# A change to a kernel

A Trainium2 kernel in Tile for eight cores. Each change is traced through the code before it is run; then its result is given, and at the end why.

## The inputs

From the reference program:

~~~python
kernel_name = 'mk_conv_preact_d2_conv_nchw384_c98793'
~~~

The reference program's inputs, by name, type and shape, before any split over the cores:

~~~text
x: bfloat16 [2, 384, 128, 128]
L0_conv_w_qkv: bfloat16 [1152, 384]
L0_conv_w_dw: bfloat16 [1152, 1, 3, 3]
L0_conv_w_proj: bfloat16 [384, 384]
L0_conv_temperature: bfloat16 [8, 1, 1]
L0_conv_a1: bfloat16 [1]
L0_conv_a2: bfloat16 [1]
L0_conv_a3: bfloat16 [1]
L0_conv_a4: bfloat16 [1]
L1_conv_fft_filter: bfloat16 [384, 8, 5]
L1_conv_w_in: bfloat16 [384, 384]
L1_conv_w_dw: bfloat16 [384, 1, 3, 3]
L1_conv_w_out: bfloat16 [384, 192]
~~~

## The kernel

This version passes the check below. Lines that stand in the diff are not repeated here, as marked.

~~~python
import numpy as np
from concourse import mybir, bass
from concourse.libnrt import PhysicalAddress, get_dma_mask_from_physical, logical_to_physical_core_id
from concourse.kernels.custom_comms.operand import DstId, remote_transfer
BF = mybir.dt.bfloat16
F32 = mybir.dt.float32
AF = mybir.ActivationFunctionType
OP = mybir.AluOpType
AX = mybir.AxisListType
GROUPS = [list(range(8))]
def input_shard_spec():
    return {}
def _consts():
    c = np.arange(384)
    g = (c[:, None] // 12 == c[None, :] // 12).astype(np.float32) / 48.0
    gm = g.reshape(3, 128, 384).transpose(1, 0, 2).copy()
    percore = np.zeros((8, 128, 4), np.float32)
    for r in range(8):
        percore[r, :, 0] = r // 4
        percore[r, :, 1] = 0.0 if r % 4 == 0 else 1.0
        percore[r, :, 2] = 0.0 if r % 4 == 3 else 1.0
    basis = []
    for v in (0, 4):
        for u in (0, 4):
            basis.append((u, v, 0, 64.0))
        for u in (1, 2, 3):
            basis += [(u, v, 0, 32.0), (u, v, 1, 32.0)]
    for v in (1, 2, 3):
        for u in range(8):
            basis += [(u, v, 0, 32.0), (u, v, 1, 32.0)]
    dft = np.zeros((128, 128), np.float32)
    sel = np.zeros((40, 128), np.float32)
    hh = np.arange(8)[:, None]
    ww = np.arange(8)[None, :]
    for i, (u, v, sn, nrm) in enumerate(basis):
        ang = 2 * np.pi * ((u * hh + v * ww) % 8) / 8
        phi = np.sin(ang) if sn else np.cos(ang)
        phi = np.where(np.abs(phi) < 1e-9, 0.0, phi)
        for pw in range(2):
            d = np.zeros((8, 16), np.float32)
            d[:, 8 * pw:8 * pw + 8] = phi
            dft[:, pw * 64 + i] = d.reshape(128)
            if v in (0, 4):
                sel[u * 5 + v, pw * 64 + i] += 0.5 / nrm
                sel[((8 - u) % 8) * 5 + v, pw * 64 + i] += 0.5 / nrm
            else:
                sel[u * 5 + v, pw * 64 + i] = 1.0 / nrm
    return gm, percore, dft, np.ascontiguousarray(dft.T), sel
def kernel(tc, ins, outs):
    nc = tc.nc
    x = ins["x"]
    out = outs[0]
    V, S, G, PE = nc.vector, nc.scalar, nc.gpsimd, nc.tensor
    pid = nc.partition_id()
    gm_np, pc_np, dft_np, idft_np, sel_np = _consts()
    gm_d = nc.inline_tensor(gm_np, name="gm_tab")
# ... lines 57 to 72 stand in the diff
            return PS.tile([128, 1024], BF, name="tr", tag="mm", bufs=6)
        def sm():
            return PS.tile([128, 512], F32, name="sm", tag="sm", bufs=1)
# ... lines 76 to 82 stand in the diff
        pc = P.tile([128, 4], F32, name="pc")
        dg = P.tile([128, 27, 128], BF, name="dg")
        xo = bufA[:, 0:3 * 34 * 128].rearrange("p (k h w) -> p k h w", k=3, h=34)
        h0 = (pid % 4) * 32
        bi = pid // 4
        xrow = x[bass.ds(bi, 1), :, :, :].rearrange("b c h w -> (b c) h w").rearrange("(k p) h w -> p k h w", p=128)
        for k in range(3):
# ... lines 90 to 113 stand in the diff
        nc.sync.dma_start(out=gm[:], in_=gm_d[:, :, :])
        nc.sync.dma_start(out=xo[:, :, 0:1, :], in_=xrow[:, :, bass.ds((h0 + 127) % 128, 1), :])
        nc.sync.dma_start(out=xo[:, :, 33:34, :], in_=xrow[:, :, bass.ds((h0 + 32) % 128, 1), :])
        nc.gpsimd.dma_start(out=s_d[:, :, :].rearrange("q m c -> (q m c)").rearrange("(a b) -> a b", a=85), in_=z)
# ... lines 118 to 139 stand in the diff
            S.activation(junk, src, AF.Square, accum_out=acc[:, k, 1:2])
            S.activation(junk, src, AF.Identity, accum_out=acc[:, k, 0:1])
            for i in range(5):
                V.bn_stats(out=bn[:, k, i, :], in_=xo[:, k, 1 + 4 * i:5 + 4 * i, :].rearrange("p h w -> p (h w)"))
            V.bn_aggr(out=bno[:, k, :], in_=bn[:, k, :, :].rearrange("p a b -> p (a b)"))
        sq1 = P.tile([128, 3], F32, name="sq1")
        V.tensor_tensor(out=sq1[:], in0=bno[:, :, 0], in1=bno[:, :, 0], op=OP.mult)
        V.tensor_tensor(out=bno[:, :, 1], in0=bno[:, :, 1], in1=sq1[:], op=OP.add)
        V.tensor_scalar(out=acc[:], in0=acc[:], scalar1=1.0 / 4096, scalar2=None, op0=OP.mult)
        V.scalar_tensor_tensor(out=st1[:], in0=bno[:], scalar=2560.0 / 4096, in1=acc[:], op0=OP.mult, op1=OP.add)
        warm = P.tile([128, 1], F32, name="warm")
        V.memset(warm[:], 1.0)
        S.activation(warm[:], warm[:], AF.Sqrt)
        def finish_stats(st, tag):
            sa = P.tile([128, 8, 6], F32, name="sa" + tag)
            with tc.collective(replica_groups=GROUPS, shared_outs=[sa[:]], sems=1) as cc:
                inc = cc.remote_dma_broadcast_einops(sa[:], st[:].rearrange("p a b -> p (a b)"), remote_sem=cc.sems[0], repeat="R p f -> S p R f")
                cc.wait_inc(cc.sems[0], inc, acquire=[sa[:]])
            ss = P.tile([128, 3, 2, 3], F32, name="ss" + tag)
            V.tensor_reduce(out=ss[:].rearrange("p k s b -> p b k s")[:, 0:2], in_=sa[:].rearrange("p (b q) (k s) -> p b k s q", b=2, k=3), axis=AX.X, op=OP.add)
            d = P.tile([128, 3, 2], F32, name="d" + tag)
            V.tensor_tensor(out=d[:], in0=ss[:, :, :, 1], in1=ss[:, :, :, 0], op=OP.subtract)
            V.scalar_tensor_tensor(out=ss[:, :, :, 2], in0=d[:], scalar=pc[:, 0:1], in1=ss[:, :, :, 0], op0=OP.mult, op1=OP.add)
            q = sm()
            for k2 in range(3):
                ks = [k for k in range(3) if abs(k - k2) <= 1]
                for k in ks:
                    PE.matmul(q[:, k2 * 6:k2 * 6 + 6], lhsT=gm[:, k, k2 * 128:(k2 + 1) * 128], rhs=ss[:, k].rearrange("p s b -> p (s b)"), start=(k == ks[0]), stop=(k == ks[-1]))
            mv = P.tile([128, 3, 2, 3], F32, name="mv" + tag)
            V.tensor_copy(out=mv[:].rearrange("p k s b -> p (k s b)"), in_=q[:, 0:18])
            r = P.tile([128, 3, 3], F32, name="r" + tag)
            V.tensor_tensor(out=r[:], in0=mv[:, :, 0, :], in1=mv[:, :, 0, :], op=OP.mult)
            V.tensor_tensor(out=r[:], in0=mv[:, :, 1, :], in1=r[:], op=OP.subtract)
            V.tensor_scalar(out=r[:], in0=r[:], scalar1=0.0, scalar2=1e-5, op0=OP.max, op1=OP.add)
            S.activation(r[:], r[:], AF.Sqrt)
            mf = P.tile([128, 3, 3], F32, name="mf" + tag)
            mh = P.tile([128, 3, 3, 2], BF, name="mh" + tag)
            V.tensor_scalar(out=mf[:], in0=mv[:, :, 0, :], scalar1=-1.0, scalar2=None, op0=OP.mult)
            V.tensor_copy(out=mh[:, :, :, 0], in_=mf[:])
            V.tensor_tensor(out=mh[:, :, :, 1], in0=mf[:], in1=mh[:, :, :, 0], op=OP.subtract)
# ... lines 180 to 195 stand in the diff
                for k in range(3):
# ... lines 197 to 224 stand in the diff
        def dwconv(q, src, j, ch, taps=range(9)):
            for tt in taps:
                dy, dx = tt // 3, tt % 3
                PE.matmul(q[:], lhsT=dg[:, j * 9 + tt, :], rhs=src[:, j, 4 * ch + dy:4 * ch + dy + 4, dx:dx + 128], start=(tt == taps[0]), stop=(tt == taps[-1]))
        def v_unit_pe(u):
            ch, j = u // 3, u % 3
            q = mm()
            dwconv(q, yv, j, ch)
            S.activation(v[:, j, ch * 512:(ch + 1) * 512], q[:], AF.Copy)
        def v_unit(u):
            ch, j = u // 3, u % 3
            q = mm()
            dwconv(q, yv, j, ch, range(9 - VM))
            prev = q[:].rearrange("p (h w) -> p h w", w=128)
            for tt in range(9 - VM, 9):
                dy, dx = tt // 3, tt % 3
                if tt == 8:
                    dst = v[:, j, ch * 512:(ch + 1) * 512].rearrange("p (h w) -> p h w", w=128)
                else:
                    da = P.tile([128, 4, 128], F32, name="da", bufs=3)
# ... lines 245 to 250 stand in the diff
        temp = P.tile([48, 1], F32, name="temp")
        av_r = P.tile([48, 4], BF, name="av_r")
        av = P.tile([48, 4], F32, name="av")
        ones = P.tile([96, 96], F32, name="ones")
        G.memset(ones[:], 1.0)
        dftm = P.tile([128, 2, 128], BF, name="dftm")
# ... lines 257 to 287 stand in the diff
            wo_r = W.tile([128, 3, 192], BF, name="wo_r")
            fl_r = W.tile([128, 3, 40], BF, name="fl_r")
            dwl_r = W.tile([128, 3, 9], BF, name="dwl_r")
            dff = W.tile([128, 2, 128], F32, name="dff")
            sel = W.tile([40, 128], F32, name="sel")
            flT = W.tile([40, 384], F32, name="flT")
            fl = ins["L1_conv_fft_filter"][:, :, :].rearrange("c u v -> c (u v)")
            w1dw = ins["L1_conv_w_dw"][:, :, :, :].rearrange("c o h w -> c (o h w)")
            dq = nc.gpsimd
            dq.dma_start(out=wp_r[:], in_=ins["L0_conv_w_proj"][:, bass.ds(pid * 48, 48)].rearrange("(j p) c -> p j c", p=128))
            dq.dma_start(out=tmpr[:], in_=ins["L0_conv_temperature"][bass.ds(pid, 1), :, :].rearrange("a b c -> a (b c)").broadcast_to([48, 1]))
            for i in range(4):
                dq.dma_start(out=av_r[:, i:i + 1], in_=ins["L0_conv_a%d" % (i + 1)][:].unsqueeze(0).broadcast_to([48, 1]))
            for (j, lo, hi) in PERM:
                p0 = 64 if lo == 320 else 0
                n = hi - lo
                dq.dma_start(out=wi_r[p0:p0 + n, j, :], in_=ins["L1_conv_w_in"][lo:hi, :])
                dq.dma_start(out=fl_r[p0:p0 + n, j, :], in_=fl[lo:hi, :])
                dq.dma_start(out=dwl_r[p0:p0 + n, j, :], in_=w1dw[lo:hi, :])
# ... lines 307 to 327 stand in the diff
            t = tp([(j * 128, wp_r[:, j, :], 128, 48) for j in range(3)])
            V.tensor_copy(out=wpT[:], in_=t[0:48, 0:384])
            S.activation(warm[:], warm[:], AF.Exp)
            gs = P.tile([96, 2, 96], F32, name="gs")
            for b in range(2):
                gq = PS.tile([96, 96], F32, name="gq", tag="gq", bufs=1)
# ... lines 334 to 343 stand in the diff
            id3 = identf[0:96, 0:96].unsqueeze(1).broadcast_to([96, 2, 96])
            dd = P.tile([96, 2, 96], F32, name="dd")
            n2 = P.tile([96, 2], F32, name="n2")
            V.tensor_tensor(out=dd[:], in0=gs[:], in1=id3, op=OP.mult)
            V.tensor_reduce(out=n2[:], in_=dd[:], axis=AX.X, op=OP.add)
            V.tensor_scalar(out=n2[:], in0=n2[:], scalar1=1e-24, scalar2=None, op0=OP.max)
            S.activation(n2[:], n2[:], AF.Sqrt)
            V.reciprocal(out=n2[:], in_=n2[:])
            V.tensor_tensor(out=dd[:], in0=id3, in1=n2[:].unsqueeze(2).broadcast_to([96, 2, 96]), op=OP.mult)
            rk = sm()
            PE.matmul(rk[0:96, 0:192], lhsT=ones[:], rhs=dd[:].rearrange("p b c -> p (b c)"), start=True, stop=True)
            at = P.tile([48, 2, 48], F32, name="at")
            wk = P.tile([48, 2, 48], F32, name="wk")
            top = P.tile([48, 2, 40], F32, name="top")
            for b in range(2):
                V.scalar_tensor_tensor(out=at[:, b], in0=gs[0:48, b, 48:96], scalar=n2[0:48, b:b + 1], in1=rk[0:48, b * 96 + 48:b * 96 + 96], op0=OP.mult, op1=OP.mult)
            V.tensor_scalar(out=at[:], in0=at[:], scalar1=temp[:], scalar2=None, op0=OP.mult)
            nm = P.tile([48, 2], F32, name="nm")
            ex = P.tile([48, 2, 48], F32, name="ex")
            for rnd in range(5):
                for b in range(2):
                    cur = at if rnd == 0 else wk
                    V.max(out=top[:, b, rnd * 8:rnd * 8 + 8], in_=cur[:, b])
                    if rnd < 4:
                        V.match_replace(out=wk[:, b], in_to_replace=top[:, b, rnd * 8:rnd * 8 + 8], in_values=cur[:, b], imm_value=-3.0e38)
                if rnd == 0:
                    V.tensor_scalar(out=nm[:], in0=top[:, :, 0], scalar1=-1.0, scalar2=None, op0=OP.mult)
                    for b in range(2):
                        S.activation(ex[:, b], at[:, b], AF.Exp, bias=nm[:, b:b + 1])
            em = P.tile([48, 2, 4, 48], F32, name="em")
            sv = P.tile([48, 2, 4], F32, name="sv")
            for b in range(2):
                for i, kk_ in enumerate([24, 32, 36, 38]):
                    V.scalar_tensor_tensor(out=em[:, b, i, :], in0=at[:, b], scalar=top[:, b, kk_ - 1:kk_], in1=ex[:, b], op0=OP.is_ge, op1=OP.mult)
            V.tensor_reduce(out=sv[:], in_=em[:], axis=AX.X, op=OP.add)
            V.reciprocal(out=sv[:], in_=sv[:])
            V.tensor_tensor(out=sv[:], in0=sv[:], in1=av[:].unsqueeze(1).broadcast_to([48, 2, 4]), op=OP.mult)
            pa = P.tile([48, 2, 48], F32, name="pa")
            for b in range(2):
                V.tensor_scalar(out=pa[:, b], in0=em[:, b, 0, :], scalar1=sv[:, b, 0:1], scalar2=None, op0=OP.mult)
                for i in range(1, 4):
                    V.scalar_tensor_tensor(out=(pb[:, b, :] if i == 3 else pa[:, b]), in0=em[:, b, i, :], scalar=sv[:, b, i:i + 1], in1=pa[:, b], op0=OP.mult, op1=OP.add)
                q = sm()
                PE.matmul(q[0:48, 0:384], lhsT=pb[:, b, :], rhs=wpT[:], start=True, stop=True)
                V.tensor_copy(out=mth[:, b, :], in_=q[0:48, 0:384])
            with tc.collective(replica_groups=GROUPS, shared_outs=[mt_d.ap()], sems=1) as cc:
                inc = cc.remote_dma_broadcast_einops(mt_d.ap(), mth[:], remote_sem=cc.sems[0], repeat="R d b o -> S b (R d) o")
                cc.wait_inc(cc.sems[0], inc, acquire=[mt_d.ap()])
            while units:
                v_unit_pe(units.pop(0))
            V.tensor_copy(out=dwl[:], in_=dwl_r[:])
            V.tensor_copy(out=f00[:], in_=fl_r[:, :, 0])
            G.tensor_copy(out=dftm[:], in_=dff[:])
            for k in range(3):
                t = tp([(j * 128, wi_r[:, j, k * 128:(k + 1) * 128], 128, 128) for j in range(3)])
                S.activation(wiT[:, k, :], t[:, 0:384], AF.Copy)
            t = tp([(j * 128, wo_r[:, j, 0:128], 128, 128) for j in range(3)])
            S.activation(woT[:, 0, :], t[:, 0:384], AF.Copy)
            t = tp([(j * 128, wo_r[:, j, 128:192], 128, 64) for j in range(3)])
            S.activation(woT[0:64, 1, :], t[0:64, 0:384], AF.Copy)
            t = tp([(j * 128, fl_r[:, j, :], 128, 40) for j in range(3)])
            S.activation(flT[:], t[0:40, 0:384], AF.Copy)
            q = mm()
            PE.matmul(q[:, 0:384], lhsT=sel[:], rhs=flT[:], start=True, stop=True)
            S.activation(ftab[:], q[:, 0:384], AF.Copy)
# ... lines 409 to 420 stand in the diff
                    for k in range(3):
                        PE.matmul(q[:], lhsT=mts[:, k, j * 128:(j + 1) * 128], rhs=v[:, k, (ch // 2) * 1024:(ch // 2 + 1) * 1024].rearrange("p (h a w) -> p a h w", h=8, a=8)[:, 4 * (ch % 2):4 * (ch % 2) + 4], start=(k == 0), stop=(k == 2))
                    xs_ = x1f[:, j, ch * 512:(ch + 1) * 512]
                    V.scalar_tensor_tensor(out=xs_, in0=q[:], scalar=1.0, in1=xs_, op0=OP.mult, op1=OP.add, accum_out=a1[:, 0, j, ch:ch + 1])
                    jk = L.tile([128, 512], BF, name="jk", bufs=2)
                    if ch > 2 and (ch * 3 + j) % 3 == 2:
                        V.scalar_tensor_tensor(out=jk[:], in0=xs_, scalar=1.0, in1=xs_, op0=OP.mult, op1=OP.mult, accum_out=a1[:, 1, j, ch:ch + 1])
                    else:
                        S.activation(jk[:], xs_, AF.Square, accum_out=a1[:, 1, j, ch:ch + 1])
            st2 = P.tile([128, 3, 2], F32, name="st2")
            V.tensor_reduce(out=st2[:].rearrange("p k s -> p s k"), in_=a1[:], axis=AX.X, op=OP.add)
            V.tensor_scalar(out=st2[:], in0=st2[:], scalar1=1.0 / 4096, scalar2=None, op0=OP.mult)
            r2, mh2 = finish_stats(st2, "2")
            S.activation(warm[:], warm[:], AF.Gelu)
            wis = P.tile([128, 3, 384], F16, name="wis")
            bi_ = P.tile([128, 3], F32, name="bi_")
            scale_w(wis, wiT, r2)
            bias_cols(bi_, wis, mh2)
            V.tensor_tensor(out=bi_[:], in0=bi_[:], in1=f00[:], op=OP.mult)
# ... lines 440 to 511 stand in the diff
                    for arm in tc.SwitchCoreId([mybir.EngineType.Pool, mybir.EngineType.SP], n=128):
                        r = arm.logical % 8
                        tgt = logical_to_physical_core_id(arm.logical - r, 0, trn_type="TRN2")
                        def put(rr, src):
                            b_, hh = rr // 4, (rr % 4) * 32 + 4 * ch
                            nc.sync.dma_start(out=out[b_, :, hh:hh + 4, :].rearrange("(k p) h w -> p k (h w)", p=128), in_=src)
# ... lines 518 to 528 stand in the diff
~~~

## The check

Each version is built for the chip and then run in the instruction-level simulator with its race detector on. The run must end, and the outputs must be finite and agree with the reference within bounds. A version can fail by a data race, a semaphore race, a deadlock, NaN or inf, wrong values, a read of memory that it has not written, or a refusal by the build. The simulator fills memory that was never written with NaN and refuses most reads of bytes that still belong to an earlier tile. Tile gives a tile its slot at its first write; tiles of one tag take their slots in the order in which the code first writes them, while other ready work may be reordered; a deadlock over slots is found when the kernel is built.

## Change 1, to the kernel above

~~~diff
--- before.py
+++ after.py
@@ -57,16 +57,17 @@
     pc_d = nc.inline_tensor(pc_np, name="pc_tab")
     dft_d = nc.inline_tensor(np.stack([dft_np, idft_np], 1), name="dft_tab")
     sel_d = nc.inline_tensor(sel_np, name="sel_tab")
-    s_d = nc.dram_tensor("s_d", [4, 255, 72], BF, kind="Internal")
+    s_d = nc.dram_tensor("s_d", [6, 255, 48], BF, kind="Internal")
     mt_d = nc.dram_tensor("mt_d", [2, 384, 384], BF, kind="Internal")
     halo_d = nc.dram_tensor("halo_d", [8, 128, 768], BF, kind="Internal")
     F16 = mybir.dt.float16
-    VM = 4
+    VM = 5
     PERM = [(0, 0, 128), (1, 192, 320), (2, 128, 192), (2, 320, 384)]
     import contextlib
     with contextlib.ExitStack() as es:
         P = es.enter_context(tc.sbuf_pool(name="P", bufs=1))
-        PS = es.enter_context(tc.tile_pool(name="PS", bufs=1, space=bass.MemoryType.PSUM))
+        es1 = es.enter_context(contextlib.ExitStack())
+        PS = es1.enter_context(tc.tile_pool(name="PS", bufs=1, space=bass.MemoryType.PSUM))
         def mm():
             return PS.tile([128, 512], F32, name="mm", tag="mm", bufs=6)
         def mt(cols=1024):
@@ -76,7 +77,7 @@
         bufA = P.tile([128, 13260], BF, name="bufA")
         bufB = P.tile([128, 13260], BF, name="bufB")
         bufV = P.tile([128, 12288], BF, name="bufV")
-        bufY = P.tile([128, 12288], BF, name="bufY")
+        bufY = P.tile([128, 24576], BF, name="bufY")
         ident = P.tile([128, 128], BF, name="ident")
         identf = P.tile([128, 128], F32, name="identf")
         gm = P.tile([128, 3, 384], F32, name="gm")
@@ -90,24 +91,24 @@
             nc.sync.dma_start(out=xo[:, k, 1:33, :], in_=xrow[:, k, bass.ds(h0, 32), :])
         wq = ins["L0_conv_w_qkv"]
         wdw = ins["L0_conv_w_dw"][:, :, :, :].rearrange("c o h w -> c (o h w)")
-        wqkT = P.tile([128, 3, 96], BF, name="wqkT")
-        wvT = P.tile([128, 3, 384], BF, name="wvT")
+        wqkT = bufV[:, 5760:8064].rearrange("p (k c) -> p k c", k=3)
+        wvT = bufV[:, 8064:9216].rearrange("p (k c) -> p k c", k=3)
         wpT = P.tile([48, 384], BF, name="wpT")
         wiT = P.tile([128, 3, 384], BF, name="wiT")
         woT = P.tile([128, 2, 384], BF, name="woT")
         dwv = P.tile([128, 3, 9], F32, name="dwv")
         dwl = P.tile([128, 3, 9], F32, name="dwl")
         f00 = P.tile([128, 3], F32, name="f00")
-        wqk_r = bufY[0:96, 2688:3072]
-        wv_r = bufY[:, 1536:2688].rearrange("p (j c) -> p j c", j=3)
+        wqk_r = bufV[0:96, 0:3072].rearrange("p (h c) -> p h c", h=8)
+        wv_r = bufV[:, 3072:4224].rearrange("p (j c) -> p j c", j=3)
         dwv_r = P.tile([128, 3, 9], BF, name="dwv_r")
         V.memset(ident[:], 0.0)
         z = bufB[0:85, 0:864]
         V.memset(z, 0.0)
         G.affine_select(out=ident[:], in_=ident[:], pattern=[[-1, 128]], compare_op=OP.not_equal, fill=1.0, base=0, channel_multiplier=1)
         V.tensor_copy(out=identf[:], in_=ident[:])
-        nc.scalar.dma_start(out=wqk_r[0:48, :], in_=wq[bass.ds(pid * 48, 48), :])
-        nc.scalar.dma_start(out=wqk_r[48:96, :], in_=wq[bass.ds(pid * 48 + 384, 48), :])
+        for i in range(2):
+            nc.scalar.dma_start(out=wqk_r[48 * i:48 * i + 48], in_=wq[384 * i:384 * i + 384, :].rearrange("(h c) x -> c h x", c=48))
         nc.scalar.dma_start(out=wv_r, in_=wq[768:1152, :].rearrange("(j p) c -> p j c", p=128))
         nc.sync.dma_start(out=pc[:], in_=pc_d[bass.ds(pid, 1), :, :].rearrange("o p f -> (o p) f"))
         nc.sync.dma_start(out=dwv_r[:], in_=wdw[768:1152, :].rearrange("(j p) t -> p j t", p=128))
@@ -118,22 +119,23 @@
         with nc.allow_non_contiguous_dma(reason="tap scatter"):
             for t in range(3):
                 for half in range(2):
-                    src = wdw[bass.ds(pid * 48 + 384 * half, 48), :].rearrange("(q c) (d e) -> e q c d", q=2, e=3)[t]
-                    nc.gpsimd.dma_start(out=s_d[2 * half:2 * half + 2, 126 + t, :].rearrange("q (c d) -> q c d", d=3), in_=src)
+                    src = wdw[bass.ds(pid * 48 + 384 * half, 48), :].rearrange("(q c) (d e) -> e q c d", q=3, e=3)[t]
+                    nc.gpsimd.dma_start(out=s_d[3 * half:3 * half + 3, 126 + t, :].rearrange("q (c d) -> q c d", d=3), in_=src)
         def tp(srcs):
             t = mt()
             for (o, a, n, m) in srcs:
                 PE.transpose(t[0:m, o:o + n], a, ident[0:n, 0:n])
             return t
-        t = tp([(k * 96, wqk_r[:, k * 128:(k + 1) * 128], 96, 128) for k in range(3)])
-        V.tensor_copy(out=wqkT[:].rearrange("p a b -> p (a b)"), in_=t[:, 0:288])
+        for k in range(3):
+            t = tp([(h * 96, wqk_r[:, h, k * 128:(k + 1) * 128], 96, 128) for h in range(8)])
+            V.tensor_copy(out=wqkT[:, k, :], in_=t[:, 0:768])
         for k in range(3):
             t = tp([(j * 128, wv_r[:, j, k * 128:(k + 1) * 128], 128, 128) for j in range(3)])
             S.activation(wvT[:, k, :], t[:, 0:384], AF.Copy)
         st1 = P.tile([128, 3, 2], F32, name="st1")
         bn = P.tile([128, 3, 5, 6], F32, name="bn")
         bno = P.tile([128, 3, 2], F32, name="bno")
-        junk = bufY[:, 0:1536]
+        junk = bufV[:, 4224:5760]
         acc = P.tile([128, 3, 2], F32, name="acc")
         for k in range(3):
             src = xo[:, k, 21:33, :].rearrange("p h w -> p (h w)")
@@ -180,16 +182,26 @@
             V.reciprocal(out=r[:], in_=r[:])
             return r, mh
         r1, mh1 = finish_stats(st1, "1")
-        wqs = P.tile([128, 2, 3, 96], F16, name="wqs")
+        wqs = P.tile([128, 3, 768], F16, name="wqs")
         wvs = P.tile([128, 3, 384], F16, name="wvs")
-        bq = P.tile([128, 2, 96], F32, name="bq")
+        bq = P.tile([128, 768], F32, name="bq")
         bv = P.tile([128, 3], F32, name="bv")
-        mB = P.tile([128, 2, 3, 2, 128], BF, name="mB")
+        mB = P.tile([128, 3, 2, 128], BF, name="mB")
         def scale_w(dst, src, r):
             V.tensor_scalar(out=dst[:, 0, :], in0=src[:, 0, :], scalar1=r[:, 0, 2:3], scalar2=None, op0=OP.mult)
             S.activation(dst[:, 1, :], src[:, 1, :], AF.Copy, scale=r[:, 1, 2:3])
             V.tensor_scalar(out=dst[:, 2, :], in0=src[:, 2, :], scalar1=r[:, 2, 2:3], scalar2=None, op0=OP.mult)
+        scale_w(wqs, wqkT, r1)
+        V.tensor_copy(out=mB[:], in_=mh1[:, :, 2, :].unsqueeze(3).broadcast_to([128, 3, 2, 128]))
+        for half in range(2):
+            q = mm()
+            for k in range(3):
+                for i in range(2):
+                    PE.matmul(q[:, 0:384], lhsT=mB[:, k, i, :], rhs=wqs[:, k, half * 384:half * 384 + 384], start=(k == 0 and i == 0), stop=(k == 2 and i == 1))
+            S.activation(bq[:, half * 384:half * 384 + 384], q[:, 0:384], AF.Copy)
         scale_w(wvs, wvT, r1)
+        one = P.tile([128, 1], F32, name="one")
+        V.tensor_scalar(out=one[:], in0=r1[:, 0, 0:1], scalar1=0.0, scalar2=1.0, op0=OP.mult, op1=OP.add)
         def bias_cols(dst, ws, mh):
             q = sm()
             for j in range(3):
@@ -197,28 +209,24 @@
                     PE.matmul(q[:, 2 * j:2 * j + 2], lhsT=ws[:, k, j * 128:(j + 1) * 128], rhs=mh[:, k, 2, :], start=(k == 0), stop=(k == 2))
             V.tensor_reduce(out=dst[:], in_=q[:, 0:6].rearrange("p (j s) -> p j s", s=2), axis=AX.X, op=OP.add)
         bias_cols(bv, wvs, mh1)
-        for b in range(2):
-            for k in range(3):
-                V.tensor_scalar(out=wqs[:, b, k, :], in0=wqkT[:, k, :], scalar1=r1[:, k, b:b + 1], scalar2=None, op0=OP.mult)
-            V.tensor_copy(out=mB[:, b], in_=mh1[:, :, b, :].unsqueeze(3).broadcast_to([128, 3, 2, 128]))
-            q = sm()
-            for k in range(3):
-                for s in range(2):
-                    PE.matmul(q[:, 0:96], lhsT=mB[:, b, k, s, :], rhs=wqs[:, b, k, :], start=(k == 0 and s == 0), stop=(k == 2 and s == 1))
-            V.tensor_copy(out=bq[:, b, :], in_=q[:, 0:96])
+        ysh = bufY[:].rearrange("p (r q n) -> p r q n", r=8, q=4)
+        with tc.sbuf_pool(name="X", bufs=1) as X, tc.collective(replica_groups=GROUPS, shared_outs=[ysh], sems=1) as cc:
+            inc = 0
+            for ck in range(4):
+                snd = X.tile([128, 8, 8, 96], BF, name="snd", bufs=2)
+                for row in range(8):
+                    for half in range(2):
+                        q = mm()
+                        for k in range(3):
+                            PE.matmul(q[:, 0:384], lhsT=xo[:, k, 1 + 8 * ck + row, :], rhs=wqs[:, k, half * 384:half * 384 + 384], start=(k == 0), stop=(k == 2))
+                        V.tensor_tensor(out=snd[:, 4 * half:4 * half + 4, row, :], in0=q[:, 0:384].rearrange("p (r c) -> p r c", r=4), in1=bq[:, half * 384:half * 384 + 384].rearrange("p (r c) -> p r c", r=4), op=OP.add)
+                inc += cc.remote_dma_broadcast_einops(ysh[:, :, ck, :], snd[:].rearrange("p s h c -> p s (h c)"), remote_sem=cc.sems[0], rearrange="R p S n -> S p R n")
+            cc.wait_inc(cc.sems[0], inc, acquire=[ysh])
         yv = bufB[:].rearrange("p (k h w) -> p k h w", k=3, h=34)
         v = bufV[:].rearrange("p (k n) -> p k n", k=3)
         G.memset(yv[:, :, :, 0:1], 0.0)
         G.memset(yv[:, :, :, 129:130], 0.0)
-        for (r0, n) in [(0, 2)] + [(2 + 4 * i, 4) for i in range(8)]:
-            for j in range(3):
-                q = mm()
-                for k in range(3):
-                    PE.matmul(q[:, 0:n * 128], lhsT=wvs[:, k, j * 128:(j + 1) * 128], rhs=xo[:, k, r0:r0 + n, :].rearrange("p h w -> p (h w)"), start=(k == 0), stop=(k == 2))
-                S.activation(yv[:, j, r0:r0 + n, 1:129], q[:, 0:n * 128].rearrange("p (h w) -> p h w", w=128), AF.Identity, bias=bv[:, j:j + 1])
-        G.tensor_scalar(out=yv[:, :, 0, :], in0=yv[:, :, 0, :], scalar1=pc[:, 1:2], scalar2=None, op0=OP.mult)
-        G.tensor_scalar(out=yv[:, :, 33, :], in0=yv[:, :, 33, :], scalar1=pc[:, 2:3], scalar2=None, op0=OP.mult)
-        V.tensor_copy(out=dwv[:], in_=dwv_r[:])
+        V.tensor_scalar(out=dwv[:], in0=dwv_r[:], scalar1=one[:], scalar2=None, op0=OP.mult)
         for j in range(3):
             for tt in range(9):
                 G.tensor_scalar(out=dg[:, j * 9 + tt, :], in0=ident[:], scalar1=dwv[:, j, tt:tt + 1], scalar2=None, op0=OP.mult)
@@ -245,6 +253,19 @@
                     dst = da[:]
                 V.scalar_tensor_tensor(out=dst, in0=yv[:, j, 4 * ch + dy:4 * ch + dy + 4, dx:dx + 128], scalar=dwv[:, j, tt:tt + 1], in1=prev, op0=OP.mult, op1=OP.add)
                 prev = dst
+        units = list(range(24))
+        for g, (r0, n) in enumerate([(0, 2)] + [(2 + 4 * i, 4) for i in range(8)]):
+            for j in range(3):
+                q = mm()
+                for k in range(3):
+                    PE.matmul(q[:, 0:n * 128], lhsT=wvs[:, k, j * 128:(j + 1) * 128], rhs=xo[:, k, r0:r0 + n, :].rearrange("p h w -> p (h w)"), start=(k == 0), stop=(k == 2))
+                S.activation(yv[:, j, r0:r0 + n, 1:129], q[:, 0:n * 128].rearrange("p (h w) -> p h w", w=128), AF.Identity, bias=bv[:, j:j + 1])
+            if g == 0:
+                G.tensor_scalar(out=yv[:, :, 0, :], in0=yv[:, :, 0, :], scalar1=pc[:, 1:2], scalar2=None, op0=OP.mult)
+            if g == 8:
+                G.tensor_scalar(out=yv[:, :, 33, :], in0=yv[:, :, 33, :], scalar1=pc[:, 2:3], scalar2=None, op0=OP.mult)
+            if g >= 2:
+                v_unit(units.pop(0))
         pb = P.tile([48, 2, 48], BF, name="pb")
         mth = P.tile([48, 2, 384], BF, name="mth")
         tmpr = P.tile([48, 1], BF, name="tmpr")
@@ -257,31 +278,12 @@
         ftab = P.tile([128, 384], F32, name="ftab")
         with tc.sbuf_pool(name="Q", bufs=1) as Q, contextlib.ExitStack() as es2:
             def t_load(qd):
-                T = Q.tile([128, 128, 72], BF, name="T", bufs=2)
+                T = Q.tile([128, 128, 48], BF, name="T", bufs=2)
                 sap = s_d[:, :, :]
-                nc.sync.dma_start(out=T[:].rearrange("p a b -> p (a b)"), in_=bass.AP(sap.tensor, qd * 255 * 72, [[72, 128], [1, 128 * 72]]))
+                nc.sync.dma_start(out=T[:].rearrange("p a b -> p (a b)"), in_=bass.AP(sap.tensor, qd * 255 * 48, [[48, 128], [1, 128 * 48]]))
                 return T
-            yqs = [bufA[:, 0:12288].rearrange("p (h c) -> p h c", c=96), bufY[:].rearrange("p (h c) -> p h c", c=96)]
-            units = list(range(24))
-            Ts = []
-            with tc.sbuf_pool(name="X", bufs=1) as X:
-                for b in (1, 0):
-                    yq = yqs[b]
-                    for i in range(16):
-                        xs = X.tile([128, 3, 1024], BF, name="xs", bufs=3)
-                        nc.sync.dma_start(out=xs[:], in_=x[b, :, 8 * i:8 * i + 8, :].rearrange("(k p) h w -> p k (h w)", p=128))
-                        if (b, i) in ((1, 8), (0, 2)):
-                            Ts.append(t_load(len(Ts)))
-                        for half in range(2):
-                            q = mm()
-                            for rr in range(4):
-                                row = half * 4 + rr
-                                for k in range(3):
-                                    PE.matmul(q[:, rr * 96:(rr + 1) * 96], lhsT=xs[:, k, row * 128:(row + 1) * 128], rhs=wqs[:, b, k, :], start=(k == 0), stop=(k == 2))
-                            hh = 8 * i + 4 * half
-                            V.tensor_tensor(out=yq[:, hh:hh + 4, :], in0=q[:, 0:384].rearrange("p (r c) -> p r c", r=4), in1=bq[:, b, :].unsqueeze(1).broadcast_to([128, 4, 96]), op=OP.add)
-                        if i % 2 == 1 and len(units) > 6:
-                            v_unit(units.pop(0))
+            yqs = [bufY[:, b * 12288:(b + 1) * 12288].rearrange("p (h c) -> p h c", c=96) for b in range(2)]
+            Ts = [t_load(0), t_load(1)]
             W = es2.enter_context(tc.sbuf_pool(name="W", bufs=1))
             wp_r = W.tile([128, 3, 48], BF, name="wp_r")
             wi_r = W.tile([128, 3, 384], BF, name="wi_r")
@@ -307,21 +309,25 @@
             dq.dma_start(out=wo_r[:], in_=ins["L1_conv_w_out"][:, :].rearrange("(j p) c -> p j c", p=128))
             dq.dma_start(out=dff[:], in_=dft_d[:, :, :])
             dq.dma_start(out=sel[:], in_=sel_d[:, :])
-            for qd in range(4):
+            cnt = 0
+            for qd in range(6):
                 T = Ts[qd]
-                for b in (1, 0):
+                for b in range(2):
                     yq = yqs[b]
-                    for c4 in range(6):
+                    for c4 in range(4):
                         q = mm()
                         for cc_ in range(4):
                             c = c4 * 4 + cc_
-                            cg = qd * 24 + c
+                            cg = qd * 16 + c
                             o = cc_ * 128
                             PE.matmul(q[:, o:o + 128], lhsT=T[:, :, 3 * c + 1], rhs=yq[:, :, cg], start=True, stop=False)
                             PE.matmul(q[:, o + 1:o + 128], lhsT=T[:, :, 3 * c], rhs=yq[:, 0:127, cg], start=False, stop=False)
                             PE.matmul(q[:, o:o + 127], lhsT=T[:, :, 3 * c + 2], rhs=yq[:, 1:128, cg], start=False, stop=True)
-                        S.activation(yq[:, :, qd * 24 + c4 * 4:qd * 24 + c4 * 4 + 4].rearrange("p h c -> p c h"), q[:].rearrange("p (c h) -> p c h", c=4), AF.Copy)
-                if qd < 2:
+                        S.activation(yq[:, :, qd * 16 + c4 * 4:qd * 16 + c4 * 4 + 4].rearrange("p h c -> p c h"), q[:].rearrange("p (c h) -> p c h", c=4), AF.Copy)
+                        cnt += 1
+                        if cnt % 4 == 2 and len(units) > 4:
+                            v_unit(units.pop(0))
+                if qd < 4:
                     Ts.append(t_load(qd + 2))
             V.tensor_copy(out=temp[:], in_=tmpr[:])
             V.tensor_copy(out=av[:], in_=av_r[:])
@@ -334,10 +340,8 @@
                 for h in range(128):
                     PE.matmul(gq[:], lhsT=yqs[b][:, h, :], rhs=yqs[b][:, h, :], start=(h == 0), stop=(h == 127))
                 V.tensor_copy(out=gs[:, b, :], in_=gq[:])
-            xr = bufY[:].rearrange("p (k h w) -> p k h w", k=3, h=32)
-            for k in range(3):
-                nc.sync.dma_start(out=xr[:, k], in_=xrow[:, k, bass.ds(h0, 32), :])
-            x1 = bufA[:, 0:12288].rearrange("p (k r a h w) -> p k r a h w", k=3, r=4, a=8, h=8)
+            xr = xo[:, :, 1:33, :]
+            x1 = bufY[:, 0:12288].rearrange("p (k r a h w) -> p k r a h w", k=3, r=4, a=8, h=8)
             for pr in range(4):
                 for k in range(3):
                     G.tensor_copy(out=x1[:, k, pr], in_=xr[:, k, 8 * pr:8 * pr + 8, :].rearrange("p h (a w) -> p a h w", a=8))
@@ -409,12 +413,12 @@
             for j in range(3):
                 for tt in range(9):
                     G.tensor_scalar(out=dg[:, j * 9 + tt, :], in0=ident[:], scalar1=dwl[:, j, tt:tt + 1], scalar2=None, op0=OP.mult)
-        with tc.sbuf_pool(name="L", bufs=1) as L:
-            mts = L.tile([128, 3, 384], BF, name="mts")
+        with tc.sbuf_pool(name="L", bufs=1) as L, contextlib.ExitStack() as es3:
+            mts = P.tile([128, 3, 384], BF, name="mts")
             nc.sync.dma_start(out=mts[:], in_=mt_d[bass.ds(bi, 1), :, :].rearrange("b c o -> (b c) o").rearrange("(k p) o -> p k o", p=128))
             S.activation(warm[:], warm[:], AF.Sqrt)
             a1 = P.tile([128, 2, 3, 8], F32, name="a1")
-            x1f = bufA[:, 0:12288].rearrange("p (k n) -> p k n", k=3)
+            x1f = bufY[:, 0:12288].rearrange("p (k n) -> p k n", k=3)
             for ch in range(8):
                 for j in range(3):
                     q = mm()
@@ -440,72 +444,77 @@
             f = bufB[:].rearrange("p (k h w) -> p k h w", k=3, h=34)
             G.memset(f[:, :, :, 0:1], 0.0)
             G.memset(f[:, :, :, 129:130], 0.0)
-            def front(pr):
-                for half in range(2):
-                    qf = [mm() for _ in range(3)]
-                    for a in range(4):
-                        pcx = half * 4 + a
-                        q = PS.tile([128, 512], F32, name="q1", tag="mm", bufs=6)
+            es1.close()
+            PL = es3.enter_context(tc.tile_pool(name="PL", bufs=1, space=bass.MemoryType.PSUM))
+            def bank(tag):
+                return PL.tile([128, 512], F32, name=tag, tag=tag, bufs=2)
+            def front(prs):
+                pairs = [(pr, a) for pr in prs for a in range(8)]
+                tpxs, sps = {}, {}
+                for tick in range(len(pairs) + 8):
+                    if tick < len(pairs):
+                        pr, a = pairs[tick]
+                        q = bank("q1")
                         for k in range(3):
-                            PE.matmul(q[:, 0:384], lhsT=x1[:, k, pr, pcx].rearrange("p h w -> p (h w)"), rhs=wis[:, k, :], start=(k == 0), stop=(k == 2))
-                        tpx = L.tile([128, 384], BF, name="tpx", bufs=3)
+                            PE.matmul(q[:, 0:384], lhsT=x1[:, k, pr, a].rearrange("p h w -> p (h w)"), rhs=wis[:, k, :], start=(k == 0), stop=(k == 2))
+                        tpx = L.tile([128, 384], BF, name="tpx", bufs=4)
                         S.activation(tpx[:], q[:, 0:384], AF.Copy)
-                        q2 = mm()
-                        PE.matmul(q2[:, 0:384], lhsT=dftm[:, 0, :], rhs=tpx[:], start=True, stop=True)
-                        sp = L.tile([128, 384], BF, name="sp", bufs=3)
+                        tpxs[tick] = tpx
+                    p = tick - 2
+                    if 0 <= p < len(pairs):
+                        q2 = bank("q2")
+                        PE.matmul(q2[:, 0:384], lhsT=dftm[:, 0, :], rhs=tpxs.pop(p)[:], start=True, stop=True)
+                        sp = L.tile([128, 384], BF, name="sp", bufs=8)
                         V.tensor_tensor(out=sp[:], in0=q2[:, 0:384], in1=ftab[:], op=OP.mult)
-                        for j in range(3):
-                            PE.matmul(qf[j][:, a * 128:(a + 1) * 128], lhsT=sp[:, j * 128:(j + 1) * 128], rhs=dftm[:, 1, :], start=True, stop=True)
-                    for j in range(3):
+                        sps[p] = sp
+                    h, j = divmod(tick - 7, 4)
+                    if 0 <= h < len(pairs) // 4 and j < 3:
+                        qf = bank("qf")
+                        for a in range(4):
+                            PE.matmul(qf[:, a * 128:(a + 1) * 128], lhsT=sps[4 * h + a][:, j * 128:(j + 1) * 128], rhs=dftm[:, 1, :], start=True, stop=True)
+                        pr, half = pairs[4 * h][0], h % 2
                         dst = f[:, j, 1 + 8 * pr:9 + 8 * pr, 1 + 64 * half:65 + 64 * half].rearrange("p h (a w) -> p a h w", a=4)
-                        src = qf[j][:].rearrange("p (a h w) -> p a h w", a=4, h=8)
+                        src = qf[:].rearrange("p (a h w) -> p a h w", a=4, h=8)
                         if j % 2 == 0:
                             S.activation(dst, src, AF.Identity, bias=bi_[:, j:j + 1])
                         else:
                             V.tensor_scalar(out=dst, in0=src, scalar1=bi_[:, j:j + 1], scalar2=None, op0=OP.add)
-            def halo():
-                hb = P.tile([128, 3, 2, 128], BF, name="hb")
-                G.tensor_copy(out=hb[:, :, 0, :], in_=f[:, :, 1, 1:129])
-                G.tensor_copy(out=hb[:, :, 1, :], in_=f[:, :, 32, 1:129])
+                    yield
+            hb = L.tile([128, 3, 2, 128], BF, name="hb")
+            hr = L.tile([128, 3, 2, 128], BF, name="hr")
+            hv = halo_d[:, :, :].rearrange("r p (k s w) -> r p k s w", k=3, s=2)
+            def halo_send():
+                V.tensor_copy(out=hb[:, :, 0, :], in_=f[:, :, 1, 1:129])
+                V.tensor_copy(out=hb[:, :, 1, :], in_=f[:, :, 32, 1:129])
                 with tc.collective(replica_groups=GROUPS, shared_outs=[halo_d.ap()], sems=1) as cc:
                     inc = cc.remote_dma_broadcast_einops(halo_d.ap(), hb[:].rearrange("p k r w -> p (k r w)"), remote_sem=cc.sems[0], repeat="R p f -> S R p f")
                     cc.wait_inc(cc.sems[0], inc, acquire=[halo_d.ap()])
-                hr = P.tile([128, 3, 2, 128], BF, name="hr")
-                hv = halo_d[:, :, :].rearrange("r p (k s w) -> r p k s w", k=3, s=2)
-                nc.sync.dma_start(out=hr[:, :, 0, :], in_=hv[bass.ds((pid + 7) % 8, 1), :, :, 1, :].rearrange("r p k w -> (r p) k w"))
-                nc.sync.dma_start(out=hr[:, :, 1, :], in_=hv[bass.ds((pid + 1) % 8, 1), :, :, 0, :].rearrange("r p k w -> (r p) k w"))
-                G.tensor_scalar(out=f[:, :, 0, 1:129], in0=hr[:, :, 0, :], scalar1=pc[:, 1:2], scalar2=None, op0=OP.mult)
-                G.tensor_scalar(out=f[:, :, 33, 1:129], in0=hr[:, :, 1, :], scalar1=pc[:, 2:3], scalar2=None, op0=OP.mult)
-            front(0)
-            front(1)
-            rb3 = L.tile([128, 12288], BF, name="rb3")
-            rbs = [t_[:].rearrange("p (r n) -> p r n", r=8) for t_ in (bufV, bufY, rb3)]
+                nc.scalar.dma_start(out=hr[:, :, 0, :], in_=hv[bass.ds((pid + 7) % 8, 1), :, :, 1, :].rearrange("r p k w -> (r p) k w"))
+                nc.scalar.dma_start(out=hr[:, :, 1, :], in_=hv[bass.ds((pid + 1) % 8, 1), :, :, 0, :].rearrange("r p k w -> (r p) k w"))
+            def halo_take():
+                V.tensor_scalar(out=f[:, :, 0, 1:129], in0=hr[:, :, 0, :], scalar1=pc[:, 1:2], scalar2=None, op0=OP.mult)
+                V.tensor_scalar(out=f[:, :, 33, 1:129], in0=hr[:, :, 1, :], scalar1=pc[:, 2:3], scalar2=None, op0=OP.mult)
+            for _ in front([0, 1]):
+                pass
+            rbs = [t_.rearrange("p (r n) -> p r n", r=8) for t_ in (bufV[:], bufY[:, 12288:24576], bufA[:, 0:12288])]
             order = [1, 2, 3, 4, 5, 6, 0, 7]
-            for n, ch in enumerate(order):
-                if ch == 2:
-                    front(2)
-                if ch == 3:
-                    front(3)
-                    halo()
-                g0 = L.tile([128, 512], BF, name="g0", bufs=2)
-                g1 = L.tile([64, 512], BF, name="g1", bufs=2)
+            rest = front([2, 3])
+            g0s, g1s, obs = {}, {}, {}
+            def advance(k):
+                for _ in range(k):
+                    next(rest, None)
+            def dwc(j, ch):
+                q = bank("dw")
+                dwconv(q, f, j, ch)
+                return q
+            def piece_out(n):
+                ch = order[n]
                 ob = L.tile([128, 3, 512], BF, name="ob", bufs=2)
-                ge = L.tile([128, 512], BF, name="ge", bufs=2)
-                ge1 = L.tile([64, 512], BF, name="ge1", bufs=2)
-                qa = mm()
-                dwconv(qa, f, 0, ch)
-                qb = mm()
-                dwconv(qb, f, 1, ch)
-                qc = mm()
-                dwconv(qc, f, 2, ch)
-                S.activation(ge[:], qa[:], AF.Gelu)
-                V.tensor_tensor(out=g0[:], in0=qb[:], in1=ge[:], op=OP.mult)
-                S.activation(ge1[:], qc[0:64, :], AF.Gelu)
-                V.tensor_tensor(out=g1[:], in0=qc[64:128, :], in1=ge1[:], op=OP.mult)
+                obs[n] = ob
                 for j in range(3):
-                    q = mm()
-                    PE.matmul(q[:], lhsT=woT[:, 0, j * 128:(j + 1) * 128], rhs=g0[:], start=True, stop=False)
-                    PE.matmul(q[:], lhsT=woT[0:64, 1, j * 128:(j + 1) * 128], rhs=g1[:], start=False, stop=True)
+                    q = bank("dw")
+                    PE.matmul(q[:], lhsT=woT[:, 0, j * 128:(j + 1) * 128], rhs=g0s[n][:], start=True, stop=False)
+                    PE.matmul(q[:], lhsT=woT[0:64, 1, j * 128:(j + 1) * 128], rhs=g1s[n][:], start=False, stop=True)
                     V.tensor_tensor(out=ob[:, j, :].rearrange("p (h a w) -> p h a w", h=4, a=8), in0=q[:].rearrange("p (h a w) -> p h a w", h=4, a=8), in1=x1[:, j, ch // 2, :, 4 * (ch % 2):4 * (ch % 2) + 4, :].rearrange("p a h w -> p h a w"), op=OP.add)
                 rb = rbs[n % 3]
                 with tc.collective(replica_groups=GROUPS, shared_outs=[rb], sems=1, alternate_barrier_sems=True) as cc:
@@ -518,11 +527,33 @@
                         if r != 0:
                             pa_ = PhysicalAddress.from_phys(tgt)
                             mask = get_dma_mask_from_physical(arm.pa.phys, tgt)
-                            cc.remote_dma_fused([remote_transfer(dst_ids=[DstId(rid=pa_.rid, pnc=pa_.pnc)], dma_engine_mask=mask, remote_sem=cc.sems[0].sem, src=ob[:].rearrange("p a b -> p (a b)"), dst=rb[:, r])])
+                            cc.remote_dma_fused([remote_transfer(dst_ids=[DstId(rid=pa_.rid, pnc=pa_.pnc)], dma_engine_mask=mask, remote_sem=cc.sems[0].sem, src=obs[n][:].rearrange("p a b -> p (a b)"), dst=rb[:, r])])
                         else:
-                            put(0, ob[:])
+                            put(0, obs[n][:])
                             cc.wait_entry_barrier(synchronizes=[rb])
                             inc = sum(bin(get_dma_mask_from_physical(logical_to_physical_core_id(arm.logical + i, 0, trn_type="TRN2"), tgt)).count("1") for i in range(1, 8))
                             cc.wait_inc(cc.sems[0], inc, acquire=[rb])
                             for rr in range(1, 8):
                                 put(rr, rb[:, rr].rearrange("p (k n) -> p k n", k=3))
+            for n, ch in enumerate(order):
+                if n == 6:
+                    halo_take()
+                ge = L.tile([128, 512], BF, name="ge", bufs=2)
+                ge1 = L.tile([64, 512], BF, name="ge1", bufs=2)
+                g0s[n] = L.tile([128, 512], BF, name="g0", bufs=2)
+                g1s[n] = L.tile([64, 512], BF, name="g1", bufs=2)
+                qa = dwc(0, ch)
+                S.activation(ge[:], qa[:], AF.Gelu)
+                advance(4)
+                if n > 0:
+                    piece_out(n - 1)
+                qb = dwc(1, ch)
+                V.tensor_tensor(out=g0s[n][:], in0=qb[:], in1=ge[:], op=OP.mult)
+                advance(4)
+                qc = dwc(2, ch)
+                S.activation(ge1[:], qc[0:64, :], AF.Gelu)
+                V.tensor_tensor(out=g1s[n][:], in0=qc[64:128, :], in1=ge1[:], op=OP.mult)
+                advance(4)
+                if n == 1:
+                    halo_send()
+            piece_out(7)
~~~

### Trace

1. Hunks in the diff's order.
 - `s_d` becomes [6,255,48]; `VM` 4→5; `PS` moves under `es1`.
 - `bufY` doubles; `wqkT`, `wvT`, `wqk_r`, `wv_r` and `junk` become slices of `bufV`.
 - Tap scatter uses q=3; transposes now cover eight heads.
 - `wqs`, `bq`, `mB` are reshaped; new `one`.
 - New collective on `ysh` replaces the `xs` loop; `snd` has 2 slots.
 - `v_unit` calls move; `T` shrinks and six are loaded.
 - `x1` goes to `bufY`, `xr` to `xo`; `mts` goes to P.
 - `es1.close()`, then `PL` with q1/q2/qf/dw; `front` becomes a generator; the halo splits; `rbs` is remapped; `piece_out` runs one piece late.

2. `bufV` slices: `wqk_r` 0:3072, `wv_r` 3072:4224, `junk` 4224:5760, `wqkT` 5760:8064 (3·768), `wvT` 8064:9216 (3·384). They are disjoint. Does `v` overwrite one too early? `scale_w(wqs, wqkT, r1)` and `scale_w(wvs, wvT, r1)` precede the first `v_unit` in the code and share the tile, so the write is ordered behind them. `wqk_r` is filled by two DMAs, partitions 0:48 and 48:96, before the transposes read it. Each `tp` over `wqk_r` writes 768 of the 1024 bf16 in one bank. Closed.

3. Tap table: 6·255·48 = 73440 = 85·864, so `z` covers it all. For q=3, c=16, d=3, the row of 48 is full. In `t_load(5)` the last element is 5·12240+127·48+6144 = 73440, exactly the end. Quads 0–2 hold q channels and 3–5 hold k channels, matching `cg = qd * 16 + c`. `Ts` starts at 2 and grows for qd 0..3, so `Ts[5]` exists. Two slots: load 2 comes after quad 0's reads. Closed.

4. Bias: `mB[:, k, i, :]` is constant along 128 output partitions, so `q` holds the bias per column on every row, copied to `bq`. Index 2 of `mh1` and `r1` is the core's own batch, selected by `pc[:, 0:1]`. Rows sent come from `xo` rows 1..32, the core's own. Correct.

5. Collective layout: core R writes `ysh[:, R, ck, :]`, offset R·3072+ck·768+row·96+c. The reader uses b·12288+h·96+c with h=(R%4)·32+8ck+row; R=5, ck=1, row=2 gives 16320 both ways. The semaphore wait uses the sum of four `inc` values, so one wait covers all chunks. Could chunk 2 overwrite `snd` slot 0 while it is being sent? `snd` is a pool tile read by the send, so its slot is reissued after that reader. `bufY` has no earlier use. Closed.

6. Units: at g the written rows of `yv` go below 4g+2. g=2 runs unit 0 (rows 0–5, have 10); g=8 runs unit 6 (ch 2, rows 8–13). Row 0 is masked at g=0, row 33 at g=8. Seven units leave 17; `cnt % 4 == 2` is met 12 times in 48, leaving 5 for `v_unit_pe`. `VM = 5` gives PE taps 0..3 and Vector taps 4..8: four `da` tiles on three slots, each dead after the next write. `dwv` is set from `dwv_r` and `one` before `dg`. Closed.

7. `x1` overwrites the lower half of `bufY`, which `yqs[0]` used; the gram matmuls reading it are earlier accesses of the same tile. `xo` is not written after its load, so `xr` still holds x. `rbs` uses `bufV` (v, dead after the x1 matmuls), upper `bufY` (dead after gram) and `bufA` (dead after the copy). All are held back by `shared_outs` and the entry barrier. Closed.

8. PSUM: 6+1+1 = 8 banks before, 4 tags × 2 = 8 after `es1.close()`. No later line calls `mm` or `sm`. The Trainium skill gives 8 banks.

9. `front` slots: `tpx` lives two ticks on 4 slots. `sp` p is written at tick p+2; group h is read at ticks 4h+7..4h+9, and `sp` 4h+8 is written at 4h+10, so 8 slots suffice. 16 pairs finish at tick 21 of 24. Two pieces advance 24 ticks, so rows 17–32 are done before n=2 (rows 12–17) and before `halo_send` reads row 32. ch 0 and ch 7 come at n=6 and 7, after `halo_take`. In `dw`, qa, three outputs, qb and qc each have readers issued before the next reuse. `piece_out(n-1)` takes its `g0s` before slot n+1 is needed. No cycle.

10. SBUF peak in bytes, padded to 32. Big buffers 126784; ident, identf, gm, pc, dg 12320; weights 4960; stats 544 plus 1216; wqs, wvs, bq, bv, mB, one 11584; da 6144; pb through ftab 4288; attention tiles 5024; mts, a1, st2, wis, bi_ 4864. P is 177728. Q adds 24576 and W 7136: 209440. The Trainium skill gives about 208 KiB usable, so about 3,400 remain. L needs 28672, less than Q plus W. It fits.

11. Collective order: does the halo collective, now between piece 0 and piece 1 rather than after piece 1, share a barrier semaphore with an unfinished piece? A core that sends piece 0 does not wait for the receiver, and pieces use `alternate_barrier_sems=True` while halo does not. If piece 0 used the same barrier semaphore as halo, an early core's halo signal could meet a slow core's piece 0 wait. The printed lines do not give how the flag picks semaphores, and the Trainium skill does not say. It stays possible, not shown.

12. Engine legality: `halo_send` copies on Vector between SBUF tiles; GpSimd touches only SBUF. `nc.scalar.dma_start` with `pid` offsets waits for halo data, and that data depends only on work already ahead of `hb` on each core. Closed.

13. The shapes, slots, banks and coverage all close. The riskiest new access is the remote write into `ysh`, closed by `cc.wait_inc(cc.sems[0], inc, acquire=[ysh])`. The one open worry is the barrier semaphore between piece 0 and halo, with thin SBUF margin behind it. The forecast is a pass.

Verdict before the run: it passes the check (chance of passing: 66 in 100).

### Result

The version passed the check.

## Why change 1 passed

A near version read memory that it had not written, or went out of bounds:

~~~text
concourse.bass_interp.WorkerFailure: Worker process crashed during simulation: 1 (exit code 1), 2 (exit code 1), 3 (exit code 1), 4 (exit code 1), 5 (exit code 1), 6 (exit code 1), 7 (exit code 1), 8 (exit code 1)
Worker 1 raised RuntimeError: Attempt to read data for sbuf tensor ob_2984 (id: 263) accessed memory that's potentially conflicting with
- wp_r_921 (line 288, id: 84)
- wi_r_922 (line 289, id: 85)
- T_1516 (line 281, id: 127)
~~~

From that version to this one:

~~~diff
--- before.py
+++ after.py
@@ -517,23 +517,23 @@
                     PE.matmul(q[:], lhsT=woT[0:64, 1, j * 128:(j + 1) * 128], rhs=g1s[n][:], start=False, stop=True)
                     V.tensor_tensor(out=ob[:, j, :].rearrange("p (h a w) -> p h a w", h=4, a=8), in0=q[:].rearrange("p (h a w) -> p h a w", h=4, a=8), in1=x1[:, j, ch // 2, :, 4 * (ch % 2):4 * (ch % 2) + 4, :].rearrange("p a h w -> p h a w"), op=OP.add)
-                    rb = rbs[n % 3]
-                    with tc.collective(replica_groups=GROUPS, shared_outs=[rb], sems=1, alternate_barrier_sems=True) as cc:
-                        for arm in tc.SwitchCoreId([mybir.EngineType.Pool, mybir.EngineType.SP], n=128):
-                            r = arm.logical % 8
-                            tgt = logical_to_physical_core_id(arm.logical - r, 0, trn_type="TRN2")
-                            def put(rr, src):
-                                b_, hh = rr // 4, (rr % 4) * 32 + 4 * ch
-                                nc.sync.dma_start(out=out[b_, :, hh:hh + 4, :].rearrange("(k p) h w -> p k (h w)", p=128), in_=src)
-                            if r != 0:
-                                pa_ = PhysicalAddress.from_phys(tgt)
-                                mask = get_dma_mask_from_physical(arm.pa.phys, tgt)
-                                cc.remote_dma_fused([remote_transfer(dst_ids=[DstId(rid=pa_.rid, pnc=pa_.pnc)], dma_engine_mask=mask, remote_sem=cc.sems[0].sem, src=obs[n][:].rearrange("p a b -> p (a b)"), dst=rb[:, r])])
-                            else:
-                                put(0, obs[n][:])
-                                cc.wait_entry_barrier(synchronizes=[rb])
-                                inc = sum(bin(get_dma_mask_from_physical(logical_to_physical_core_id(arm.logical + i, 0, trn_type="TRN2"), tgt)).count("1") for i in range(1, 8))
-                                cc.wait_inc(cc.sems[0], inc, acquire=[rb])
-                                for rr in range(1, 8):
-                                    put(rr, rb[:, rr].rearrange("p (k n) -> p k n", k=3))
+                rb = rbs[n % 3]
+                with tc.collective(replica_groups=GROUPS, shared_outs=[rb], sems=1, alternate_barrier_sems=True) as cc:
+                    for arm in tc.SwitchCoreId([mybir.EngineType.Pool, mybir.EngineType.SP], n=128):
+                        r = arm.logical % 8
+                        tgt = logical_to_physical_core_id(arm.logical - r, 0, trn_type="TRN2")
+                        def put(rr, src):
+                            b_, hh = rr // 4, (rr % 4) * 32 + 4 * ch
+                            nc.sync.dma_start(out=out[b_, :, hh:hh + 4, :].rearrange("(k p) h w -> p k (h w)", p=128), in_=src)
+                        if r != 0:
+                            pa_ = PhysicalAddress.from_phys(tgt)
+                            mask = get_dma_mask_from_physical(arm.pa.phys, tgt)
+                            cc.remote_dma_fused([remote_transfer(dst_ids=[DstId(rid=pa_.rid, pnc=pa_.pnc)], dma_engine_mask=mask, remote_sem=cc.sems[0].sem, src=obs[n][:].rearrange("p a b -> p (a b)"), dst=rb[:, r])])
+                        else:
+                            put(0, obs[n][:])
+                            cc.wait_entry_barrier(synchronizes=[rb])
+                            inc = sum(bin(get_dma_mask_from_physical(logical_to_physical_core_id(arm.logical + i, 0, trn_type="TRN2"), tgt)).count("1") for i in range(1, 8))
+                            cc.wait_inc(cc.sems[0], inc, acquire=[rb])
+                            for rr in range(1, 8):
+                                put(rr, rb[:, rr].rearrange("p (k n) -> p k n", k=3))
             for n, ch in enumerate(order):
                 if n == 6:
~~~

The place most easily broken is the send of `ob` in `piece_out`. One tile is 3·512 bf16, 3072 bytes a partition. Each pass of `for j in range(3)` writes only `ob[:, j, :]`, 1024 bytes, while both `src=obs[n][:].rearrange("p a b -> p (a b)")` and `put(0, obs[n][:])` read all 3072.

In this version `rb = rbs[n % 3]` and the collective stand one level out, after the loop over `j`. Every column therefore has its writer in the code before the first read, and Tile orders the reads behind those writes.

In the near version the same lines stand inside the loop. The first collective follows `j` = 0, with 1024 bytes written and 2048 not. `ob` belongs to pool `L`, opened after `Q` and `W` closed, so its bytes can be theirs. The message says so: the read of `ob_2984` met `wp_r`, `wi_r` and `T`, tiles of `W` and `Q`. It does not name the reading instruction; likely it is the first send or `put` of piece 0.

The deciding rule comes from the check and the message: the simulator refuses most reads of bytes that still belong to an earlier tile, and it refused this one. Sending three times per piece was not run to its end.

On a chip. No chip run of this version is shown, and a pass in the simulator leaves that open.

The trace in hindsight. The forecast was right. The sums recount: 209440 bytes at the peak, about 3,400 below about 208 KiB; 28672 for `L`; offset 16320 both ways; 12 further units, leaving 5.

Step 9 came nearest to the deciding place with "three outputs", but it checked banks and slots. No step asked whether all of `ob` is written before the send.

Step 11 rested on a guess, "does not wait for the receiver", which the printed lines do not settle. The result shows no semaphore race reported between piece 0 and the halo in the simulator, and that the thin space margin builds.

To carry over. When a loop body that fills a tile slice by slice is moved into a function together with a send of the whole tile, check at which indentation the send stands: every slice needs its write before the first whole read.
